# Bidirectional Mamba block, then six windowed-attention and gated feed-forward transformer layers

A Trainium2 kernel in raw Bass, and a series of changes to it. Each change is traced through the code, then its result is given.

The kernel normalises 4096 tokens held as 128 channels by columns, runs a Mamba scan in two directions per sequence, and then applies six transformer layers. In each layer the engines run software-pipelined stages: `run_stages` walks an order list, and a stage with lag k works on tile `i - k`, first for the 32 attention tiles and then for the eight 512-column feed-forward chunks. The PSUM tensor `ps` is split into two banks each for projected heads (`A`), scores (`S`), transposes and output (`T`) and mixed rows (`G`), and the feed-forward part reuses all eight banks. Each stage but `add_ff` raises its own semaphore in `done` once per tile or chunk, and `after` waits for `base + tile + 1`. `last_turn` computes which earlier user of a `T` bank must have been read before that bank is written again.

## The inputs

The reference program's inputs, by name, type and shape:

~~~text
L0_attn_x: float32 [4, 1024, 128]
L0_attn_ln_w: float32 [128]
L0_attn_ln_b: float32 [128]
L0_attn_f_W_in: float32 [512, 128]
L0_attn_f_W_conv: float32 [256, 4]
L0_attn_f_b_conv: float32 [256]
L0_attn_f_W_x: float32 [40, 256]
L0_attn_f_W_dt: float32 [256, 8]
L0_attn_f_b_dt: float32 [256]
L0_attn_f_A_log: float32 [256, 16]
L0_attn_f_D: float32 [256]
L0_attn_f_W_out: float32 [128, 256]
L0_attn_b_W_in: float32 [512, 128]
L0_attn_b_W_conv: float32 [256, 4]
L0_attn_b_b_conv: float32 [256]
L0_attn_b_W_x: float32 [40, 256]
L0_attn_b_W_dt: float32 [256, 8]
L0_attn_b_b_dt: float32 [256]
L0_attn_b_A_log: float32 [256, 16]
L0_attn_b_D: float32 [256]
L0_attn_b_W_out: float32 [128, 256]
L0_ffn_Wqkv: float32 [6, 128, 3072]
L0_ffn_q_scale: float32 [6, 64]
L0_ffn_k_scale: float32 [6, 64]
L0_ffn_Wo: float32 [6, 1024, 128]
L0_ffn_ln_g: float32 [6, 128]
L0_ffn_ln_b: float32 [6, 128]
L0_ffn_W1: float32 [6, 128, 682]
L0_ffn_b1: float32 [6, 682]
L0_ffn_W2: float32 [6, 341, 128]
L0_ffn_b2: float32 [6, 128]
~~~

## The kernel

This version passes the check below. Parts that the changes do not touch are left out, as marked.

~~~python
from contextlib import ExitStack
import numpy as np
import concourse.bass as bass
from concourse import mybir
F32 = mybir.dt.float32
F32R = mybir.dt.float32r
BF16 = mybir.dt.bfloat16
ALU = mybir.AluOpType
ACT = mybir.ActivationFunctionType
AX_X = mybir.AxisListType.X
P = 128
BANK = 512
BATCH, SEQ, DIM = 4, 1024, 128
TOKENS = BATCH * SEQ
HALF_BANKS = SEQ // BANK
D_INNER, D_STATE, D_CONV, DT_RANK = 256, 16, 4, 8
HALVES = D_INNER // P
EPS = 1e-5
CONV_W, CONV_B, DT_B, A_LOG, D_SKIP = 0, 8, 10, 12, 44
PACKED = 46
BC_ROWS = 3 * 2 * D_STATE
class Steps:
    def __init__(self, sem, base=0):
        self.sem, self.base, self.count = sem, base, 0
    def mark(self, instruction):
        instruction.then_inc(self.sem, 1)
        self.count += 1
    def wait(self, eng):
        eng.wait_ge(self.sem, self.base + self.count)
def layer_norm_block(nc, ctx, sems, number, ones_mean, eps_col, src, out, work, finish, place=None):
# ... lines 31 to 33 left out
    stats = ctx.enter_context(nc.psum_tensor(f"stats{number}", [P, chunks, BANK], F32))
    with nc.Block() as block:
        @block.tensor
        def _(pe):
            for c in range(chunks):
                pe.matmul(stats[:, c, :], ones_mean[:, :], src[:, c * BANK:(c + 1) * BANK],
                          start=True, stop=True).then_inc(mean_ready, 1)
            for c in range(chunks):
                pe.wait_ge(squared, base + c + 1)
                pe.matmul(stats[:, c, :], ones_mean[:, :], work[:, c * BANK:(c + 1) * BANK],
                          start=True, stop=True).then_inc(var_ready, 1)
        @block.vector
        def _(dve):
# ... lines 47 to 74 left out
def mamba(nc, xn, resid, weights):
    win, wx, wdt, wout, packed, ident, sel_b, sel_c = weights
    with ExitStack() as ctx:
        def sb(name, shape, dt=F32):
            return ctx.enter_context(nc.sbuf_tensor(name, shape, dt))
        def sem(name):
            return ctx.enter_context(nc.semaphore(name))
        UNITS = D_STATE * HALVES
        AHEAD = 4
        PAD = D_CONV
# ... lines 85 to 98 left out
        ps = ctx.enter_context(nc.psum_tensor("mamba_ps", [P, 8, BANK], F32))
# ... lines 100 to 112 left out
            def run(eng):
                body(0, 0, 0, True, False)
                with eng.Fori(0, BATCH - 1) as b:
                    body(2 * b + 1, b, 1, False, False)
                    body(2 * b + 2, b + 1, 0, False, False)
                body(2 * BATCH - 1, BATCH - 1, 1, False, True)
            return run
        def earlier(s, i, k):
            return not (isinstance(s, int) and s == 0 and i < k)
        PROJECT_AT = {3: 0, 4: 1, 5: 2, 6: 3, 7: 4, 8: 5, 9: 6}
        SOFTPLUS_AT, CONV_AT, SPLIT_AT, DT_AT, DTX_AT = 10, {5: 0, 6: 1}, 10, 12, 15
        LEAD_DECAYS = 3
        GATE_AT, OUTPUT_AT = 1, 2
        with nc.Block() as block:
            @block.tensor
            def _(pe):
                reader = [None]
                def take_turn(now):
                    if reader[0]:
                        pe.wait_ge(*reader[0])
                    reader[0] = now
# ... lines 134 to 158 left out
                def b_rows(s, d, n):
                    if earlier(s, n, 1):
                        pe.wait_ge(drive_ready, UNITS * s + 2 * n)
                    for c in range(HALF_BANKS):
                        last = pe.matmul(b_ps[:, c, :], sel_b[:, n, :], bc[:, d, c * BANK:(c + 1) * BANK], start=True, stop=True)
                    last.then_inc(b_ready, 1)
                def c_rows(s, d, n):
                    take_turn((c_copied, D_STATE * s + n + 1))
                    for c in range(HALF_BANKS):
                        last = pe.matmul(turn[:, c, :], sel_c[:, n, :], bc[:, d, c * BANK:(c + 1) * BANK], start=True, stop=True)
                    last.then_inc(c_ready, 1)
                def add_read(s, n, h):
# ... lines 171 to 176 left out
                    last.then_inc(summed, 1)
                def output(s, d):
                    take_turn((resid_done, s + 1))
                    for h in range(HALVES):
# ... lines 181 to 185 left out
                def lead(s, d):
                    pe.wait_ge(bc_ready, s + 1)
                    b_rows(s, d, 0)
                    c_rows(s, d, 0)
# ... lines 190 to 243 left out
                def softplus(s, d):
                    for h in range(HALVES):
                        act.wait_ge(abs_ready, HALVES * s + h + 1)
                        act.activation(dt_pad[:, d, h, PAD:], dt_pad[:, d, h, PAD:], ACT.Exp, scale=-1.0).then_inc(exp_done, 1)
                    for h in range(HALVES):
                        act.wait_ge(exp_done, HALVES * s + h + 1)
                        act.activation(dt_pad[:, d, h, PAD:], dt_pad[:, d, h, PAD:], ACT.Ln, bias=1.0).then_inc(log_done, 1)
# ... lines 251 to 258 left out
                def copy_c(s, n):
                    act.wait_ge(c_ready, D_STATE * s + n + 1)
                    if earlier(s, n, 2):
                        act.wait_ge(read_ready, UNITS * s + 2 * (n - 1))
                    act.copy(c_row[:, n % 2, :], turn).then_inc(c_copied, 1)
# ... lines 264 to 285 left out
            def _(dve):
# ... lines 287 to 289 left out
                def turn_tokens(b):
                    dve.tensor_copy(x_back[:, ::-1], xn[:, bass.ds(b * SEQ, SEQ)]).then_inc(turned, 1)
                def convolve(s, d, h):
                    steps = Steps(conv_step, HALVES * (D_CONV - 2) * s + (D_CONV - 2) * h)
# ... lines 294 to 315 left out
                def add_relu(s, d):
                    for h in range(HALVES):
                        dve.wait_ge(log_done, HALVES * s + h + 1)
                        dve.wait_ge(relu_ready, HALVES * s + h + 1)
                        dve.tensor_tensor(dt_pad[:, d, h, PAD:], dt_pad[:, d, h, PAD:], dtx[:, d, h, :],
                                          ALU.add).then_inc(dt_ready, 1)
                def times_xc(s, d):
                    for h in range(HALVES):
                        dve.wait_ge(dt_ready, HALVES * s + h + 1)
                        dve.wait_ge(xc_ready, HALVES * s + h + 1)
                        dve.tensor_tensor(dtx[:, d, h, :], dt_pad[:, d, h, PAD:], xc[:, d, h, :], ALU.mult).then_inc(dtx_ready, 1)
                def gate(s, d):
# ... lines 328 to 332 left out
                    for h in range(HALVES):
                        dve.wait_ge(skip_added, HALVES * s + h + 1)
                        dve.wait_ge(zs_ready, HALVES * s + h + 1)
                        dve.tensor_tensor(zs[:, d, h, :], xc[:, d, h, :], zs[:, d, h, :], ALU.mult).then_inc(gated_ready, 1)
                def add_output(s, b, d):
                    dve.wait_ge(out_ready, s + 1)
                    if d:
# ... lines 340 to 345 left out
                def body(s, b, d, first, last):
                    for n in range(D_STATE):
# ... lines 348 to 357 left out
                        for h in range(HALVES):
# ... lines 359 to 363 left out
                            dve.tensor_tensor_scan(state[:, u % 4, :], decay[:, h, n % AHEAD, :], drive[:, h, :],
                                                   0.0, ALU.mult, ALU.add).then_inc(state_ready, 1)
                        if n == GATE_AT and not last and not d:
                            turn_tokens(b)
                        if n == OUTPUT_AT and not first:
                            add_output(s - 1, b - 1 + d, 1 - d)
                        if n in CONV_AT and not last:
                            convolve(s + 1, 1 - d, CONV_AT[n])
                        if n == SPLIT_AT and not last:
                            split_bc(s + 1, 1 - d)
                        if n == DT_AT and not last:
                            add_relu(s + 1, 1 - d)
                        if n == DTX_AT and not last:
                            times_xc(s + 1, 1 - d)
                for h in range(HALVES):
# ... lines 379 to 383 left out
                gate(2 * BATCH - 1, 1)
                add_output(2 * BATCH - 1, BATCH - 1, 1)
            @block.gpsimd
            def _(pool):
# ... lines 388 to 396 left out
DEPTH, HEADS, HEAD_DIM, WINDOW = 6, 16, 64, 32
PAIRS = HEADS // 2
INNER = HEADS * HEAD_DIM
HIDDEN = int(DIM * 4 * 2 / 3)
HIDDEN_PARTS = [(0, P), (P, P), (2 * P, HIDDEN - 2 * P)]
QK_SCALE = 8.0
TILES = TOKENS // P
SEQ_TILES = SEQ // P
CHUNKS = TOKENS // BANK
SEQ_CHUNKS = SEQ // BANK
CHUNK_TILES = TILES // CHUNKS
WINDOWS = P // WINDOW
PAD = WINDOW
SEQ_STEP = SEQ + PAD
COLUMNS = BATCH * SEQ_STEP + PAD
K_RING = 3
HIDDEN_ROW = -1e30
NORM_FLOOR = 1e-24
LN_G, LN_B, OUT_B, A_B, GATE_B = 0, 1, 2, 3, 6
LAYER_PACKED = 9
def column(token):
    return token // SEQ * SEQ_STEP + PAD + token % SEQ
def halves_of(x, token, width):
    first = column(token)
    return x[0:64, first:first + width], x[64:128, first + 1:first + 1 + width]
def shifted(x, token, width):
    first = column(token)
    return x[:, first:first + width]
ACT_ORDER = [(4, "copy_heads1"), (5, "copy_probs0"), (5, "copy_probs1"), (4, "copy_heads3"), (2, "square0"),
             (3, "clamp"), (3, "copy_rows"), (5, "copy_mixed0"), (5, "copy_mixed1"), (4, "exponent"),
             (2, "square1"), (3, "copy_heads0"), (0, "round"), (3, "copy_heads2")]
POOL_ORDER = [(2, "rotated1"), (0, "rest"), (2, "inverse_norm"), (2, "normed0"), (2, "normed1"),
              (3, "normalise_probs"), (1, "rotated0")]
PE_ORDER = [(2, "row_turn"), (3, "score"), (4, "mix1"), (1, "project1"), (2, "head_turn0"), (4, "output"),
            (2, "head_turn2"), (2, "head_turn1"), (3, "prob_turn0"), (3, "prob_turn1"), (2, "head_turn3"),
            (0, "project0"), (3, "mix0")]
DVE_ORDER = [(3, "invert_sum"), (4, "add_output"), (1, "cosines1"), (1, "sines1"), (1, "squares1"), (0, "sines0"),
             (0, "cosines0"), (2, "find_max"), (2, "subtract_max"), (0, "squares0"), (2, "sum_probs")]
TURN_READERS = {"head_turn0": "copy_heads0", "head_turn1": "copy_heads1", "head_turn2": "copy_heads2",
                "head_turn3": "copy_heads3", "row_turn": "copy_rows", "prob_turn0": "copy_probs0",
                "prob_turn1": "copy_probs1", "output": "add_output"}
TURNS = [(lag, name) for lag, name in PE_ORDER if name in TURN_READERS]
TURN_BANK = {name: k % 2 for k, (_, name) in enumerate(TURNS)}
FF_PE_ORDER = [(2, "gate2"), (2, "value1"), (2, "gate1"), (0, "mean"), (2, "value0"), (3, "ff_output"),
               (0, "variance"), (2, "value2"), (1, "gate0")]
FF_ACT_ORDER = [(3, "gelu2"), (1, "log"), (1, "rstd"), (2, "gelu1"), (0, "square"), (2, "gelu0")]
FF_DVE_ORDER = [(3, "product2"), (0, "centre"), (1, "scale"), (1, "affine"), (1, "round_high"),
                (1, "rest_high"), (2, "product1"), (2, "product0"), (3, "add_ff")]
def run_stages(order, stages, count):
    for i in range(count + max(lag for lag, _ in order)):
        for lag, name in order:
            if 0 <= i - lag < count:
                stages[name](i - lag, (i - lag) % 2)
def last_turn(name, tile):
    k = [n for _, n in TURNS].index(name)
    lag = TURNS[k][0]
    step = 0
    while True:
        k -= 2
        if k < 0:
            k, step = k + len(TURNS), step - 1
        used = tile + (lag + step - TURNS[k][0])
        if 0 <= used < TILES:
            return TURNS[k][1], used
        if tile + lag + step < 0:
            return None, None
def transformer(nc, ctx, ident, xa, xb, hbm, x_low, x_ready):
    def sb(name, shape, dt=F32):
        return ctx.enter_context(nc.sbuf_tensor(name, shape, dt))
    def sem(name):
        return ctx.enter_context(nc.semaphore(name))
# ... lines 468 to 473 left out
    head_scale = sb("head_scale", [P, 2, HEAD_DIM])
    rope_l = sb("rope_l", [P, 4, SEQ_TILES, HEAD_DIM])
    sight_rows = sb("sight_rows", [WINDOW + 1, 2, P], BF16)
    sight_hidden = sb("sight_hidden", [WINDOW + 1, BANK], BF16)
# ... lines 478 to 485 left out
    row_scratch = nc.dram_tensor("row_scratch", (WINDOW + TOKENS, DIM), F32).ap()
# ... lines 487 to 489 left out
    rnorm = sb("rnorm", [P, 2, 2 * HEADS])
    q_t = sb("q_t", [P, 2, PAIRS, P])
    k_t = sb("k_t", [P, K_RING, PAIRS, 2, P])
    prob = sb("prob", [P, 2, HEADS, 2 * WINDOW])
    stat = sb("stat", [P, 2, 2, HEADS])
# ... lines 495 to 498 left out
    ps = ctx.enter_context(nc.psum_tensor("ps", [P, 8, BANK], F32))
    A, S, T, G = 0, 2, 4, 6
# ... lines 501 to 512 left out
    CONSTS_SET = 9
    def ff(odd):
        return (qk[:, odd, 0:BANK], qk[:, odd, BANK:2 * BANK],
                [sq[0:m, 2 * odd:2 * odd + 2, :].rearrange("p a n -> p (a n)")[:, k * BANK:(k + 1) * BANK]
                 for k, (_, m) in enumerate(HIDDEN_PARTS)])
    STATS, OUT, GATE, VALUE = 0, 1, (4, 5, 2), (3, 6, 7)
    def after(eng, base, *producers):
        for name, tile in producers:
            eng.wait_ge(done[name], base + tile + 1)
    def indexed(name, f, n):
        return {f"{name}{i}": f(i) for i in range(n)}
    with nc.Block() as block:
        @block.sync
        def _(sp):
# ... lines 527 to 531 left out
            for l in range(DEPTH):
# ... lines 533 to 536 left out
                if l:
                    for name in ("sines0", "cosines0", "sines1", "cosines1"):
                        sp.wait_ge(done[name], TILES * l)
                sp.dma_start(rope_l[:, :, :, :], hbm["rope"]).then_inc(rope_loaded, 16)
                if l:
                    sp.wait_ge(done["output"], TILES * l)
                sp.dma_start(w_in, hbm["w_qk"][l]).then_inc(wqk_loaded, 16)
                sp.dma_start(w_v, hbm["w_v"][l]).then_inc(wvo_loaded, 16)
# ... lines 545 to 549 left out
                sp.dma_start(lp[:, :], hbm["lp"][l]).then_inc(wff_loaded, 16)
                for t in range(TILES):
                    n = TILES * l + t
                    sp.wait_ge(done["copy_rows"], n + 1)
                    sp.dma_start(row_scratch[WINDOW + t * P:WINDOW + (t + 1) * P, :], rows[:, t % 2, :]).then_inc(rows_stored, 16)
                    sp.wait_ge(rows_stored, 16 * n + 32)
                    if n >= 2:
                        sp.wait_ge(done["mix1"], n - 1)
                    seen = row_scratch[t * P:t * P + 2 * WINDOW, :]
                    seen = bass.AP(seen.tensor, seen.offset, [(DIM, 2 * WINDOW), (WINDOW * DIM, WINDOWS), (1, DIM)])
                    for h in range(2):
                        sp.dma_start(x_rows[64 * h:64 * h + 64, t % 2, :, :], seen).then_inc(rows_loaded, 16)
        @block.tensor
        def _(pe):
            pe.wait_ge(const_set, CONSTS_SET)
            pe.wait_ge(const_loaded, 32)
            with pe.Fori(0, DEPTH) as l:
                base, ff_base = l * TILES, l * CHUNKS
                pe.wait_ge(x_ready, ff_base + CHUNKS)
                def fold_values():
                    pe.wait_ge(wvo_loaded, 32 * l + 32)
                    for h in range(HEADS):
                        rows = slice(64 * (h % 2), 64 * (h % 2) + 64)
                        last = pe.matmul(ps[:, S + 2 * (h % 2) + h // 8, (h // 2 % 4) * P:(h // 2 % 4 + 1) * P],
                                         w_v[rows, h // 2, :], w_o[rows, h // 2, :], start=True, stop=True)
                    last.then_inc(vo_ready, 1)
                def turn_bank_free(name, t):
                    user, tile = last_turn(name, t)
                    if user:
                        after(pe, base, (TURN_READERS[user], tile))
                    elif TURN_BANK[name] == 0:
                        pe.wait_ge(vo_copied, 4 * l + 3)
                    else:
                        pe.wait_ge(vo_copied, 4 * l + 4)
                    return T + TURN_BANK[name]
                def project(part):
                    def stage(t, odd):
                        after(pe, base, ("rest", t))
                        if part == 0 and t == 0:
                            pe.wait_ge(wqk_low, l + 1)
                            fold_values()
                        if part:
                            after(pe, base, ("cosines0", t), ("sines0", t))
                        elif t:
                            after(pe, base, ("cosines1", t - 1), ("sines1", t - 1))
                        for c in range(2):
                            cols = slice(part * INNER + c * BANK, part * INNER + (c + 1) * BANK)
                            for k, (xpart, wpart) in enumerate([(0, 0), (1, 0), (0, 1)]):
                                last = pe.matmul(ps[:, A + c, :], xs_parts[:, odd, xpart, :],
                                                 w_qk[:, wpart, cols], start=k == 0, stop=k == 2)
                        last.then_inc(done[f"project{part}"], 1)
                    return stage
                def head_turn(c):
                    def stage(t, odd):
                        after(pe, base, (f"normed{c // 2}", t))
                        bank = turn_bank_free(f"head_turn{c}", t)
                        for j in range(4):
                            col = c * BANK + j * P
                            last = pe.transpose(ps[:, bank, j * P:(j + 1) * P], qk[:, odd, col:col + P], ident[:, :])
                        last.then_inc(done[f"head_turn{c}"], 1)
                    return stage
                def row_turn(t, odd):
                    bank = turn_bank_free("row_turn", t)
                    pe.transpose(ps[:, bank, 0:P], shifted(xa, t * P, P), ident[:, :]).then_inc(done["row_turn"], 1)
                def score(t, odd):
                    after(pe, base, ("copy_heads0", t), ("copy_heads1", t), ("copy_heads2", t), ("copy_heads3", t))
                    if t:
                        after(pe, base, ("subtract_max", t - 1))
                    else:
                        pe.wait_ge(vo_copied, 4 * l + 4)
                    for half in range(2):
                        pe.matmul(ps[:, S + half, :], sight_rows[:, int(t % SEQ_TILES == 0), :], sight_hidden[:, :],
                                  start=True, stop=False, skip_group_check=True)
                    for a in range(PAIRS):
                        for w in range(WINDOWS):
                            own = k_t[:, t % K_RING, a, :, w * WINDOW:(w + 1) * WINDOW]
                            back = own.offset - WINDOW if w else k_t[:, (t - 1) % K_RING, a, :, P - WINDOW:P].offset
                            keys = bass.AP(own.tensor, back, [own.ap[0], own.ap[1], (own.offset - back, 2), (1, WINDOW)])
                            last = pe.matmul(ps[w * WINDOW:(w + 1) * WINDOW, S + a // 4, (a % 4) * P:(a % 4 + 1) * P],
                                             q_t[:, odd, a, w * WINDOW:(w + 1) * WINDOW], keys, start=False, stop=True,
                                             skip_group_check=True)
                    last.then_inc(done["score"], 1)
                def prob_turn(c):
                    def stage(t, odd):
                        after(pe, base, ("normalise_probs", t))
                        bank = turn_bank_free(f"prob_turn{c}", t)
                        for j in range(4):
                            a = 4 * c + j
                            last = pe.transpose(ps[:, bank, j * P:(j + 1) * P],
                                                prob[:, odd, 2 * a:2 * a + 2, :].rearrange("p h k -> p (h k)"), ident[:, :])
                        last.then_inc(done[f"prob_turn{c}"], 1)
                    return stage
                def mix(r):
                    def stage(t, odd):
                        if r:
                            after(pe, base, ("copy_mixed0", t))
                        else:
                            after(pe, base, ("copy_probs0", t), ("copy_probs1", t))
                            pe.wait_ge(rows_loaded, 32 * (base + t) + 32)
                            if t:
                                after(pe, base, ("copy_mixed1", t - 1))
                        for w in (2 * r, 2 * r + 1):
                            for h in range(2):
                                rows = slice(64 * h, 64 * h + 64)
                                last = pe.matmul(ps[:, G + h, (w % 2) * 256:(w % 2 + 1) * 256],
                                                 x_rows[rows, odd, w, :], prob_t[rows, :, w * WINDOW:(w + 1) * WINDOW],
                                                 start=True, stop=True, skip_group_check=True)
                        last.then_inc(done[f"mix{r}"], 1)
                    return stage
                def output(t, odd):
                    after(pe, base, ("copy_mixed0", t), ("copy_mixed1", t))
                    bank = turn_bank_free("output", t)
                    for a in range(PAIRS):
                        for h in range(2):
                            last = pe.matmul(ps[:, bank, 0:P], w_vo[:, 2 * a + h, :], mixed[:, odd, a, h, :],
                                             start=a + h == 0, stop=a == PAIRS - 1 and h == 1)
                    last.then_inc(done["output"], 1)
                run_stages(PE_ORDER, {**indexed("project", project, 2), **indexed("head_turn", head_turn, 4),
                                      "row_turn": row_turn, "score": score, **indexed("prob_turn", prob_turn, 2),
                                      **indexed("mix", mix, 2), "output": output}, TILES)
                def mean(c, odd):
                    after(pe, base, ("add_output", CHUNK_TILES * (c + 1) - 1))
                    if c == 0:
                        after(pe, base, ("cosines1", TILES - 1), ("sines1", TILES - 1))
                    else:
                        after(pe, ff_base, ("log", c - 1))
                    pe.matmul(ps[:, STATS, :], ones_mean[:, :], shifted(xb, c * BANK, BANK),
                              start=True, stop=True).then_inc(done["mean"], 1)
                def variance(c, odd):
                    after(pe, ff_base, ("square", c), ("centre", c))
                    pe.matmul(ps[:, STATS, :], ones_mean[:, :], ff(odd)[1], start=True, stop=True).then_inc(done["variance"], 1)
                def hidden(name, reader, bank, first):
                    def part(k):
                        lo, m = HIDDEN_PARTS[k]
                        def stage(c, odd):
                            if c == 0:
                                pe.wait_ge(w1_low, l + 1)
                                if bank[k] < T:
                                    after(pe, base, ("subtract_max", TILES - 1))
                                else:
                                    after(pe, base, ("add_output", TILES - 1))
                            after(pe, ff_base, ("rest_high", c))
                            if c:
                                after(pe, ff_base, (f"{reader}{k}", c - 1))
                            for i, (wpart, xpart) in enumerate([(0, 0), (1, 0), (0, 1)]):
                                last = pe.matmul(ps[0:m, bank[k], :], w1_parts[:, wpart, first + lo:first + lo + m],
                                                 ff_parts[:, odd, xpart, :], start=i == 0, stop=i == 2)
                            last.then_inc(done[f"{name}{k}"], 1)
                        return stage
                    return part
                def ff_output(c, odd):
                    if c == 0:
                        pe.wait_ge(wff_loaded, 48 * l + 48)
                    else:
                        pe.wait_ge(x_ready, ff_base + CHUNKS + c)
                    after(pe, ff_base, *[(f"product{k}", c) for k in range(3)])
                    for k, (lo, m) in enumerate(HIDDEN_PARTS):
                        last = pe.matmul(ps[:, OUT, :], w2[0:m, k, :], ff(odd)[2][k], start=k == 0, stop=k == 2)
                    last.then_inc(done["ff_output"], 1)
                run_stages(FF_PE_ORDER, {
# ... lines 710 to 712 left out
        def _(act):
            act.wait_ge(const_set, CONSTS_SET)
            with act.Fori(0, DEPTH) as l:
                base, ff_base = l * TILES, l * CHUNKS
                act.preload_act_table_set("natural_log_exp_and_others")
                def copy_folded():
                    for k in range(4):
                        act.wait_ge(vo_ready, l + 1)
                        act.copy(w_vo[:, (k % 2) * 8 + k // 2:(k % 2) * 8 + k // 2 + 7:2, :],
                                 ps[:, S + k, :].rearrange("p (j n) -> p j n", j=4)).then_inc(vo_copied, 1)
                def round_high(t, odd):
                    if t < 2:
                        act.wait_ge(x_ready, ff_base + CHUNKS)
                    else:
                        after(act, base, ("project1", t - 2))
                    act.copy(xs_parts[:, odd, 0, :], shifted(xa, t * P, P)).then_inc(done["round"], 1)
                def square(part):
                    def stage(t, odd):
                        after(act, base, (f"project{part}", t))
                        if t:
                            after(act, base, (f"squares{part}", t - 1))
                        act.activation(sq[:, part, :], heads_ps, ACT.Square).then_inc(done[f"square{part}"], 1)
                        if t == 0 and part == 0:
                            copy_folded()
                    return stage
                def clamp(t, odd):
                    after(act, base, ("squares0", t), ("squares1", t))
                    act.activation(ssq[:, odd, :], ssq[:, odd, :], ACT.Relu, bias=minus_floor[:, 0:1]).then_inc(done["clamp"], 1)
                def copy_heads(c):
                    def stage(t, odd):
# ... lines 743 to 748 left out
                        if c < 2:
                            act.copy(q_t[:, odd, pairs, :], bank).then_inc(done[name], 1)
                            return
                        act.copy(k_t[0:64, t % K_RING, pairs, 0, :], bank[0:64])
                        act.copy(k_t[64:128, t % K_RING, pairs, 1, :], bank[64:128]).then_inc(done[name], 1)
                    return stage
                def copy_rows(t, odd):
                    after(act, base, ("row_turn", t))
                    if t >= 2:
                        act.wait_ge(rows_stored, 16 * (base + t - 2) + 32)
                    act.copy(rows[:, odd, :], ps[:, T + TURN_BANK["row_turn"], 0:P]).then_inc(done["copy_rows"], 1)
                def exponent(t, odd):
                    after(act, base, ("subtract_max", t))
                    act.activation(prob[:, odd, :, :], prob[:, odd, :, :], ACT.Exp, scale=QK_SCALE).then_inc(done["exponent"], 1)
                def copy_probs(c):
                    def stage(t, odd):
                        after(act, base, (f"prob_turn{c}", t))
                        if t:
                            after(act, base, ("mix0", t - 1), ("mix1", t - 1))
                        act.copy(prob_t[:, 4 * c:4 * c + 4, :], ps[:, T + TURN_BANK[f"prob_turn{c}"], :].rearrange(
                            "p (j n) -> p j n", j=4)).then_inc(done[f"copy_probs{c}"], 1)
# ... lines 770 to 787 left out
                def square_chunk(c, odd):
                    xc, work, hid = ff(odd)
                    after(act, ff_base, ("centre", c))
                    if c >= 2:
                        after(act, ff_base, ("scale", c - 2))
                    act.activation(work, xc, ACT.Square).then_inc(done["square"], 1)
                def log(c, odd):
                    after(act, ff_base, ("variance", c))
                    act.activation(ff(odd)[1], ps[:, STATS, :], ACT.Ln, bias=eps_col[:, 0:1]).then_inc(done["log"], 1)
                def rstd(c, odd):
                    work = ff(odd)[1]
                    after(act, ff_base, ("log", c))
                    act.activation(work, work, ACT.Exp, scale=-0.5).then_inc(done["rstd"], 1)
# ... lines 801 to 816 left out
        def _(dve):
# ... lines 818 to 825 left out
            with dve.Fori(0, DEPTH) as l:
                base, ff_base = l * TILES, l * CHUNKS
                def table(part, i, t):
                    tile = t % SEQ_TILES
                    return rope_l[:, 2 * part + i, tile:tile + 1, :].to_broadcast([P, HEADS, HEAD_DIM])
# ... lines 831 to 851 left out
                def cosines(part):
# ... lines 853 to 861 left out
                    return stage
                def find_max(t, odd):
                    after(dve, base, ("score", t))
                    dve.tensor_reduce(stat[:, odd, 0, :], score_ps, AX_X, ALU.max).then_inc(done["find_max"], 1)
                def subtract_max(t, odd):
                    after(dve, base, ("find_max", t))
                    if t >= 2:
                        after(dve, base, ("prob_turn0", t - 2), ("prob_turn1", t - 2))
                    dve.tensor_tensor(prob[:, odd], score_ps, stat[:, odd, 0, :].unsqueeze(2).to_broadcast(
                        [P, HEADS, 2 * WINDOW]), ALU.subtract).then_inc(done["subtract_max"], 1)
                def sum_probs(t, odd):
                    after(dve, base, ("exponent", t))
                    if t >= 2:
                        after(dve, base, ("normalise_probs", t - 2))
                    dve.tensor_reduce(stat[:, odd, 1, :], prob[:, odd], AX_X, ALU.add).then_inc(done["sum_probs"], 1)
                def invert_sum(t, odd):
                    after(dve, base, ("sum_probs", t))
                    dve.reciprocal(stat[:, odd, 1, :], stat[:, odd, 1, :]).then_inc(done["invert_sum"], 1)
                def add_output(t, odd):
                    after(dve, base, ("output", t))
                    out = ps[:, T + TURN_BANK["output"], 0:P]
                    (old_low, old_high), (low, high) = halves_of(xa, t * P, P), halves_of(xb, t * P, P)
                    dve.tensor_tensor(low, out[0:64, :], old_low, ALU.add).then_inc(out_low, 1)
                    dve.wait_ge(out_low, base + t + 1)
                    dve.tensor_tensor(high, out[64:128, :], old_high, ALU.add).then_inc(done["add_output"], 1)
                run_stages(DVE_ORDER, {
                    **indexed("squares", squares, 2), **indexed("sines", sines, 2), **indexed("cosines", cosines, 2),
                    "find_max": find_max, "subtract_max": subtract_max, "sum_probs": sum_probs, "invert_sum": invert_sum,
                    "add_output": add_output}, TILES)
                def centre(c, odd):
                    xc, work, hid = ff(odd)
                    after(dve, ff_base, ("mean", c))
                    if c < 2:
                        after(dve, base, *[(f"head_turn{k}", TILES - 1) for k in range(4)])
                    dve.tensor_tensor(xc, shifted(xb, c * BANK, BANK), ps[:, STATS, :], ALU.subtract).then_inc(done["centre"], 1)
                def scale(c, odd):
                    xc, work, hid = ff(odd)
                    after(dve, ff_base, ("rstd", c))
                    dve.tensor_tensor(xc, xc, work, ALU.mult).then_inc(done["scale"], 1)
# ... lines 901 to 907 left out
                def round_chunk(c, odd):
                    after(dve, ff_base, ("affine", c))
                    if c >= 2:
                        after(dve, ff_base, *[(f"{name}{k}", c - 2) for name in ("gate", "value") for k in range(3)])
                    dve.tensor_copy(ff_parts[:, odd, 0, :], ff(odd)[0]).then_inc(done["round_high"], 1)
                def rest_chunk(c, odd):
                    after(dve, ff_base, ("round_high", c))
                    dve.tensor_tensor(ff_parts[:, odd, 1, :], ff(odd)[0], ff_parts[:, odd, 0, :].bitcast(F32),
                                      ALU.subtract).then_inc(done["rest_high"], 1)
                def product(k):
                    m = HIDDEN_PARTS[k][1]
                    def stage(c, odd):
                        hid = ff(odd)[2][k]
                        after(dve, ff_base, (f"value{k}", c), (f"gelu{k}", c))
                        dve.scalar_tensor_tensor(out=hid, in0=ps[0:m, VALUE[k], :], scalar=lp[0:m, A_B + k:A_B + k + 1],
                                                 in1=hid, op0=ALU.add, op1=ALU.mult).then_inc(done[f"product{k}"], 1)
# ... lines 924 to 936 left out
        def _(pool):
            pool.memset(k_t[:, 0:2], 0.0).then_inc(const_set, 1)
            pool.memset(k_t[:, 2:3], 0.0).then_inc(const_set, 1)
            pool.wait_ge(const_loaded, 32)
            pool.wait_ge(const_set, CONSTS_SET)
            with pool.Fori(0, DEPTH) as l:
# ... lines 943 to 945 left out
                for part in range(2):
                    scale = head_scale[:, part, :]
                    partner = scale.rearrange("p (s d) -> p s d", s=2)[:, ::-1, :]
                    pool.tensor_tensor(rope_l[:, 2 * part], rope_l[:, 2 * part],
                                       scale.unsqueeze(1).to_broadcast([P, SEQ_TILES, HEAD_DIM]), ALU.mult).then_inc(rope_ready, 1)
                    pool.tensor_tensor(rope_l[:, 2 * part + 1].rearrange("p t (s d) -> p t s d", s=2),
                                       rope_l[:, 2 * part + 1].rearrange("p t (s d) -> p t s d", s=2),
# ... lines 953 to 957 left out
                pool.tensor_tensor(w_qk[:, 1, :], w_in, w_qk[:, 0, :].bitcast(F32), ALU.subtract).then_inc(wqk_low, 1)
                def rest(t, odd):
                    after(pool, base, ("round", t))
                    pool.tensor_tensor(xs_parts[:, odd, 1, :], shifted(xa, t * P, P), xs_parts[:, odd, 0, :].bitcast(F32),
                                       ALU.subtract).then_inc(done["rest"], 1)
                def inverse_norm(t, odd):
                    after(pool, base, ("clamp", t))
                    r = rnorm[:, odd, :]
# ... lines 966 to 968 left out
                    pool.tensor_tensor(r, r, minus_half[:, 0:1].to_broadcast([P, 2 * HEADS]),
                                       ALU.pow).then_inc(done["inverse_norm"], 1)
                def rotated(part):
                    def stage(t, odd):
                        cols = slice(part * INNER, (part + 1) * INNER)
                        after(pool, base, (f"cosines{part}", t), (f"sines{part}", t))
                        pool.tensor_tensor(qk[:, odd, cols], qk[:, odd, cols], sq[:, 2 + part, :],
                                           ALU.add).then_inc(done[f"rotated{part}"], 1)
                    return stage
                def normed(part):
                    def stage(t, odd):
                        heads = qk[:, odd, part * INNER:(part + 1) * INNER].rearrange("p (h d) -> p h d", d=HEAD_DIM)
                        after(pool, base, (f"rotated{part}", t), ("inverse_norm", t))
                        norms = rnorm[:, odd, part * HEADS:(part + 1) * HEADS].unsqueeze(2).to_broadcast([P, HEADS, HEAD_DIM])
                        pool.tensor_tensor(heads, heads, norms, ALU.mult).then_inc(done[f"normed{part}"], 1)
                    return stage
                def normalise_probs(t, odd):
                    after(pool, base, ("invert_sum", t))
                    inverse = stat[:, odd, 1, :].unsqueeze(2).to_broadcast([P, HEADS, 2 * WINDOW])
                    pool.tensor_tensor(prob[:, odd], prob[:, odd], inverse, ALU.mult).then_inc(done["normalise_probs"], 1)
                run_stages(POOL_ORDER, {"rest": rest, **indexed("rotated", rotated, 2), **indexed("normed", normed, 2),
                                        "inverse_norm": inverse_norm, "normalise_probs": normalise_probs}, TILES)
# ... lines 991 to 994 left out
def program(nc, hbm, out):
    with ExitStack() as ctx:
        def sb(name, shape, dt=F32):
            return ctx.enter_context(nc.sbuf_tensor(name, shape, dt))
        def sem(name):
            return ctx.enter_context(nc.semaphore(name))
# ... lines 1001 to 1008 left out
        with ExitStack() as front:
            def fsb(name, shape, dt=F32):
                return front.enter_context(nc.sbuf_tensor(name, shape, dt))
# ... lines 1012 to 1029 left out
                def _(dve):
                    dve.memset(ones_mean[:, :], 1.0 / DIM).then_inc(consts, 1)
                    dve.memset(eps_col[:, :], EPS).then_inc(consts, 1)
                    dve.wait_ge(consts, 2)
            with ExitStack() as norms:
                u = norms.enter_context(nc.sbuf_tensor("u", [P, TOKENS], F32))
                work = norms.enter_context(nc.sbuf_tensor("work", [P, TOKENS], F32))
                def add_input(dve, cols, steps):
                    steps.wait(dve)
                    dve.tensor_tensor(resid[:, cols], xn[:, cols], u[:, cols], ALU.add).then_inc(resid_started, 1)
                def affine(dve, cols, steps):
                    steps.wait(dve)
                    dve.tensor_scalar(xn[:, cols], xn[:, cols], ln[:, 0:1], ln[:, 1:2], ALU.mult, ALU.add).then_inc(resid_started, 1)
# ... lines 1043 to 1048 left out
                def _(sp):
                    sp.wait_ge(loaded, 16 * len(loads))
            mamba(nc, xn, resid, (win, wx, wdt, wout, packed, ident, sel[:, 0:D_STATE, :], sel[:, D_STATE:, :]))
        with ExitStack() as back:
            xa = back.enter_context(nc.sbuf_tensor("xa", [P, COLUMNS], F32))
            xb = back.enter_context(nc.sbuf_tensor("xb", [P, COLUMNS], F32))
            with ExitStack() as norms:
                u = norms.enter_context(nc.sbuf_tensor("u2", [P, TOKENS], F32))
                work = norms.enter_context(nc.sbuf_tensor("work2", [P, TOKENS], F32))
# ... lines 1058 to 1073 left out
                def _(dve):
                    for c in range(CHUNKS):
                        cols = slice(c * BANK, (c + 1) * BANK)
                        low, high = halves_of(xa, c * BANK, BANK)
                        dve.tensor_tensor(resid[0:64, cols], resid[0:64, cols], low, ALU.add).then_inc(sum_low, 1)
                        dve.tensor_tensor(resid[64:128, cols], resid[64:128, cols], high, ALU.add).then_inc(sum_ready, 1)
                @block.sync
                def _(sp):
                    for c in range(CHUNKS):
                        sp.wait_ge(sum_low, c + 1)
                        sp.wait_ge(sum_ready, c + 1)
                        sp.dma_start(out[:, c * BANK:(c + 1) * BANK], resid[:, c * BANK:(c + 1) * BANK]).then_inc(stored, 16)
                    sp.wait_ge(stored, 16 * CHUNKS)
# ... lines 1087 to 1145 left out
def kernel(**inputs):
# ... lines 1147 to 1150 left out
    hbm = {name[:-4]: nc.dram_tensor(name, array.shape, mybir.dt.from_np(array.dtype), kind="ExternalInput").ap()
           for name, array in arrays.items()}
    out = nc.dram_tensor("out_hbm", (P, TOKENS), F32, kind="ExternalOutput").ap()
# ... lines 1154 to 1157 left out
~~~

## The check

Each version is built for the chip and then run in the instruction-level simulator with its race detector on. The run must end, and the outputs must be finite and agree with the reference within bounds. A version can fail by a data race (a PSUM bank conflict among them), a semaphore race, a deadlock, NaN or inf, wrong values, a read of memory that it has not written, or a refusal by the build. The simulator fills memory that was never written with NaN and refuses most reads of bytes that still belong to an earlier tile.

## Change 1, to the kernel above

~~~diff
--- before.py
+++ after.py
@@ -623,10 +623,13 @@
                     for a in range(PAIRS):
                         for w in range(WINDOWS):
                             own = k_t[:, t % K_RING, a, :, w * WINDOW:(w + 1) * WINDOW]
-                            back = own.offset - WINDOW if w else k_t[:, (t - 1) % K_RING, a, :, P - WINDOW:P].offset
-                            keys = bass.AP(own.tensor, back, [own.ap[0], own.ap[1], (own.offset - back, 2), (1, WINDOW)])
-                            last = pe.matmul(ps[w * WINDOW:(w + 1) * WINDOW, S + a // 4, (a % 4) * P:(a % 4 + 1) * P],
-                                             q_t[:, odd, a, w * WINDOW:(w + 1) * WINDOW], keys, start=False, stop=True,
+                            out = ps[w * WINDOW:(w + 1) * WINDOW, S + a // 4, (a % 4) * P:(a % 4 + 1) * P]
+                            if w == 0 and t % SEQ_TILES == 0:
+                                out, keys = out.rearrange("p (h k) -> p h k", h=2)[:, :, WINDOW:], own
+                            else:
+                                back = own.offset - WINDOW if w else k_t[:, (t - 1) % K_RING, a, :, P - WINDOW:P].offset
+                                keys = bass.AP(own.tensor, back, [own.ap[0], own.ap[1], (own.offset - back, 2), (1, WINDOW)])
+                            last = pe.matmul(out, q_t[:, odd, a, w * WINDOW:(w + 1) * WINDOW], keys, start=False, stop=True,
                                              skip_group_check=True)
                     last.then_inc(done["score"], 1)
                 def prob_turn(c):
@@ -670,7 +673,7 @@
                 def mean(c, odd):
                     after(pe, base, ("add_output", CHUNK_TILES * (c + 1) - 1))
                     if c == 0:
-                        after(pe, base, ("cosines1", TILES - 1), ("sines1", TILES - 1))
+                        after(pe, base, ("cosines1", TILES - 1), ("sines1", TILES - 1), ("square1", TILES - 1))
                     else:
                         after(pe, ff_base, ("log", c - 1))
                     pe.matmul(ps[:, STATS, :], ones_mean[:, :], shifted(xb, c * BANK, BANK),
~~~

The change makes `score` write only the own-key columns for window 0 of each sequence's first tile, and makes the first `mean` of a layer also wait for the last `square1`. Two things are to be checked: whether the columns of `ps` left unwritten there still hold valid masked scores for `find_max` and `subtract_max`, and whether the narrowed `out` pattern matches `own` element for element.

In `score`, two matmuls of `sight_rows[:, int(t % SEQ_TILES == 0), :]` with `sight_hidden` write `ps[:, S + half, :]` with `start=True`: 128 partitions and all 512 columns of both score banks, before any key product. The later matmuls use `start=False` and add only at the columns they address. The skipped columns therefore hold the mask's own value, which already had to hide another tile's keys there. `find_max` waits for `("score", t)`, raised by the last matmul, and `subtract_max` waits for `find_max`, so both read written, masked scores.

In the general case `keys` runs over head, then back or own, then 32 keys, which puts own key k of head h at column 64h + 32 + k. The narrowed `out` is 32 partitions by 2 by 32, at columns 64h + 32 + k. `own` is 2 by 32 in the same order, so 64 elements meet 64.

The added wait needs `square1` of tile 31, which needs `project1` of tile 31; `pe` issues all of `PE_ORDER` before any `mean`.

Verdict: it passes the check.

Result: the version passed the check.

## Change 2, to the kernel above

~~~diff
--- before.py
+++ after.py
@@ -589,9 +589,9 @@
                             pe.wait_ge(wqk_low, l + 1)
                             fold_values()
                         if part:
-                            after(pe, base, ("cosines0", t), ("sines0", t))
+                            after(pe, base, ("cosines0", t), ("sines0", t), ("square0", t))
                         elif t:
-                            after(pe, base, ("cosines1", t - 1), ("sines1", t - 1))
+                            after(pe, base, ("cosines1", t - 1), ("sines1", t - 1), ("square1", t - 1))
                         for c in range(2):
                             cols = slice(part * INNER + c * BANK, part * INNER + (c + 1) * BANK)
                             for k, (xpart, wpart) in enumerate([(0, 0), (1, 0), (0, 1)]):
@@ -670,7 +670,7 @@
                 def mean(c, odd):
                     after(pe, base, ("add_output", CHUNK_TILES * (c + 1) - 1))
                     if c == 0:
-                        after(pe, base, ("cosines1", TILES - 1), ("sines1", TILES - 1))
+                        after(pe, base, ("cosines1", TILES - 1), ("sines1", TILES - 1), ("square1", TILES - 1))
                     else:
                         after(pe, ff_base, ("log", c - 1))
                     pe.matmul(ps[:, STATS, :], ones_mean[:, :], shifted(xb, c * BANK, BANK),
~~~

The change makes `project1` also wait for `square0`, `project0` for the preceding tile's `square1`, and the first `mean` of a layer for the last `square1`. Two things are to be checked: whether `act` can reach each awaited square under `ACT_ORDER` without needing work that `pe` issues after the wait, and whether each wait names the tile whose read of `ps` must precede the overwrite.

`project1` of t stands in pe iteration t+1 and `square0` of t in act iteration t+2. Ahead of it `act` has `copy_heads1`/`copy_heads3` of t-2 and `copy_probs` of t-3, and in iteration t+1 `clamp`, `copy_rows` and `copy_heads0`/`copy_heads2` of t-2, `copy_mixed` of t-4, `exponent` of t-3, `square1` of t-1 and `round` of t+1. By the pe lags, all their matmuls fall in pe iteration t or before. `project0` of t, entry twelve, awaits `square1` of t-1 in act iteration t+1; the latest matmuls this needs are `row_turn`, `score`, `mix1` and `project1`, entries one to four of the same pe iteration. `mean` follows the whole of `PE_ORDER`. No wait looks forward.

Both parts write `ps[:, A + c, :]`, banks 0 and 1. `project1` of t replaces the heads of `project0` of t, which `square0` of t reads. `project0` of t replaces those of `project1` of t-1, and `mean` those of tile 31 in bank 0. Each square counts once per tile and `after` waits for `base + tile + 1`, so each count covers exactly that tile's read.

Verdict: it passes the check.

Result: the version passed the check.

## Change 3, on top of change 1

~~~diff
--- before.py
+++ after.py
@@ -673,7 +673,7 @@
                 def mean(c, odd):
                     after(pe, base, ("add_output", CHUNK_TILES * (c + 1) - 1))
                     if c == 0:
-                        after(pe, base, ("cosines1", TILES - 1), ("sines1", TILES - 1), ("square1", TILES - 1))
+                        after(pe, base, ("cosines1", TILES - 1), ("sines1", TILES - 1))
                     else:
                         after(pe, ff_base, ("log", c - 1))
                     pe.matmul(ps[:, STATS, :], ones_mean[:, :], shifted(xb, c * BANK, BANK),
~~~

The change removes the wait for the last tile's `square1` from the first `mean` of each layer, leaving the waits for `add_output`, `cosines1` and `sines1`. Two things are to be checked: whether another chain of waits orders the last `square1` read of `ps` before `mean` overwrites bank `STATS`, and whether that same read is ordered before `ff_output` overwrites bank `OUT`.

`square1` of tile 31 has lag 2 and runs in act iteration 33; `clamp` of tile 31 has lag 3 and runs in act iteration 34. The Trainium skill's PSUM page states that ScalarE's queue is strict FIFO, and `clamp` also waits for `("squares1", t)`, the reader of what `square1` writes. On the pool, `inverse_norm` waits for `("clamp", t)` and `normed0` waits for `("inverse_norm", t)`. On `pe`, `head_turn0` of tile 31 waits for `("normed0", t)`. `run_stages(PE_ORDER, ...)` stands before the feed-forward stages, so `pe` has passed that wait before it issues the first `mean`. The read of bank 0 is therefore finished when `mean` writes `STATS`.

`square1` reads 1024 columns of heads, which `project` put in `ps[:, A + c, :]`, banks 0 and 1, so the same instruction also covers `OUT`, bank 1. `ff_output` comes later than `mean` on the same `pe` queue and so stands behind the same `head_turn0` wait. The other readers, `cosines1` and `sines1` of tile 31, are still awaited by the first `mean`, ahead of both writes.

Verdict: it passes the check.

Result: the version passed the check.
